# A change to a kernel

A Trainium2 kernel in Tile for eight cores. Each change is traced through the code before it is run; then its result is given, and at the end why.

## The inputs

From the reference program:

~~~python
kernel_name = 'mk_xattn_seq_d2_seqx_r4_e73dd4'
~~~

The reference program's inputs, by name, type and shape, before any split over the cores:

~~~text
x: bfloat16 [64, 128, 320]
ctx_768: bfloat16 [64, 128, 192]
L0_xattn_Wq: bfloat16 [320, 320]
L0_xattn_Wk: bfloat16 [192, 320]
L0_xattn_Wv: bfloat16 [192, 320]
L0_xattn_Wq_ca: bfloat16 [4, 320]
L0_xattn_Wk_ca: bfloat16 [192, 320]
L0_xattn_Wv_ca: bfloat16 [192, 320]
L0_xattn_Wout: bfloat16 [320, 320]
L0_xattn_b_out: bfloat16 [320]
L1_xattn_n1_g: bfloat16 [320]
L1_xattn_n1_b: bfloat16 [320]
L1_xattn_q1: bfloat16 [320, 320]
L1_xattn_k1: bfloat16 [320, 320]
L1_xattn_v1: bfloat16 [320, 320]
L1_xattn_o1_w: bfloat16 [320, 320]
L1_xattn_o1_b: bfloat16 [320]
L1_xattn_n2_g: bfloat16 [320]
L1_xattn_n2_b: bfloat16 [320]
L1_xattn_q2: bfloat16 [320, 320]
L1_xattn_k2: bfloat16 [192, 320]
L1_xattn_v2: bfloat16 [192, 320]
L1_xattn_o2_w: bfloat16 [320, 320]
L1_xattn_o2_b: bfloat16 [320]
L1_xattn_n3_g: bfloat16 [320]
L1_xattn_n3_b: bfloat16 [320]
L1_xattn_ff_w1: bfloat16 [320, 2560]
L1_xattn_ff_b1: bfloat16 [2560]
L1_xattn_ff_w2: bfloat16 [1280, 320]
L1_xattn_ff_b2: bfloat16 [320]
~~~

## The kernel

This version passes the check below.

~~~python
import concourse.bass as bass
import concourse.tile as tile
from concourse import mybir
from contextlib import ExitStack
F32 = mybir.dt.float32
BF = mybir.dt.bfloat16
AF = mybir.ActivationFunctionType
OP = mybir.AluOpType
AX = mybir.AxisListType
NB = 8
D = 320
DP = 384
C = 192
CP = 256
K3 = (0, 1, 2)
K2 = (0, 1)
SC0 = 40.0 ** -0.5
SC1 = 16.0 ** -0.5
RLO = 1e-30
RHI = 1e30
def input_shard_spec():
    ax = ("core_a", "core_b", "hbm")
    return {"x": (ax, None, None), "ctx_768": (ax, None, None)}
def kernel(tc: tile.TileContext, ins: dict, outs: list) -> None:
    nc = tc.nc
    out = outs[0]
    ins = {k: v[tuple(slice(None) for _ in v.shape)] for k, v in ins.items()}
    es = ExitStack()
    with es:
        cp = es.enter_context(tc.tile_pool(name="const", bufs=1))
        wp = es.enter_context(tc.tile_pool(name="work", bufs=2))
        att = ExitStack()
        ap_ = att.enter_context(tc.tile_pool(name="attc", bufs=1))
        ps = es.enter_context(tc.psum_pool(name="ps", bufs=1))
        def mm_ps(shape, dt=F32, name="mm"):
            return ps.tile(shape, dt, name=name, tag="mm", bufs=4)
        def ev(eng, o, i):
            if eng == "v":
                nc.vector.tensor_copy(out=o, in_=i)
            elif eng == "s":
                nc.scalar.copy(out=o, in_=i)
            else:
                nc.gpsimd.tensor_copy(out=o, in_=i)
        xg, cg = [], []
        for g in range(2):
            xg.append(ap_.tile([128, 4, DP], BF, name=f"x_in{g}"))
            cg.append(ap_.tile([128, 4, CP], BF, name=f"c_in{g}"))
        def load_act(g):
            nc.sync.dma_start(out=cg[g][:, :, 0:C], in_=ins["ctx_768"][4 * g : 4 * g + 4].rearrange("b s d -> s b d"))
            nc.scalar.dma_start(out=xg[g][:, :, 0:D], in_=ins["x"][4 * g : 4 * g + 4].rearrange("b s d -> s b d"))
        def alloc_w(name, rows, cols, pad=0, pool=None):
            return (pool or ap_).tile([128, (rows + 127) // 128, cols + pad], BF, name="w_" + name)
        def load_w(t, name, rows, cols, e0, e1):
            full = rows // 128
            src = ins[name]
            e0.dma_start(out=t[:, 0:full, 0:cols], in_=src[0 : full * 128, :].rearrange("(c p) n -> p c n", p=128))
            rem = rows - full * 128
            if rem:
                e1.dma_start(out=t[0:rem, full, 0:cols], in_=src[full * 128 : rows, :])
        wq = wp.tile([128, 3, DP], BF, name="w_wq", tag="bq")
        wk = wp.tile([128, 2, D], BF, name="w_wk", tag="bk")
        wv = alloc_w("wv", C, D)
        wqca = ap_.tile([4, DP], BF, name="wqca")
        wkca = alloc_w("wkca", C, D, 64)
        wvca = alloc_w("wvca", C, D, 64)
        wout = alloc_w("wout", D, D)
        q1 = alloc_w("q1", D, D, 64)
        k1 = alloc_w("k1", D, D, 64)
        v1 = alloc_w("v1", D, D)
        o1 = alloc_w("o1", D, D)
        q2 = alloc_w("q2", D, D, 64)
        k2 = alloc_w("k2", C, D, 64)
        v2 = alloc_w("v2", C, D)
        o2 = alloc_w("o2", D, D)
        w1 = alloc_w("w1", D, 2560, pool=cp)
        w2 = alloc_w("w2", 1280, D, pool=cp)
        vecs = cp.tile([6, DP], BF, name="vecs")
        b2bc = cp.tile([128, D], BF, name="b2bc")
        ident = cp.tile([128, 128], BF, name="ident")
        nc.gpsimd.memset(ident[:], 1.0)
        nc.gpsimd.affine_select(out=ident[:], in_=ident[:], pattern=[[-1, 128]], compare_op=OP.is_equal,
                                fill=0.0, base=0, channel_multiplier=1)
        nc.vector.memset(cg[0][:, :, C:CP], 0.0)
        nc.vector.memset(xg[0][:, :, D:DP], 0.0)
        nc.vector.memset(wk[64:128, 1, :], 0.0)
        nc.vector.memset(wq[64:128, 2, :], 0.0)
        nc.vector.memset(wqca[:, D:DP], 0.0)
        nc.vector.memset(cg[1][:, :, C:CP], 0.0)
        nc.vector.memset(xg[1][:, :, D:DP], 0.0)
        for t in (wv, wkca, wvca, k2, v2):
            nc.vector.memset(t[64:128, 1, :], 0.0)
        nc.vector.memset(wq[:, :, D:DP], 0.0)
        for t in (wkca, wvca):
            nc.vector.memset(t[:, :, D:DP], 0.0)
        for t in (wout, q1, k1, v1, o1, q2, o2, w1):
            nc.vector.memset(t[64:128, 2, :], 0.0)
        nc.vector.memset(vecs[:, D:DP], 0.0)
        load_act(0)
        load_w(wk, "L0_xattn_Wk", C, D, nc.sync, nc.sync)
        load_w(wq, "L0_xattn_Wq", D, D, nc.scalar, nc.scalar)
        nc.scalar.dma_start(out=wqca[:, 0:D], in_=ins["L0_xattn_Wq_ca"])
        load_w(wv, "L0_xattn_Wv", C, D, nc.sync, nc.sync)
        load_act(1)
        load_w(wkca, "L0_xattn_Wk_ca", C, D, nc.sync, nc.sync)
        load_w(wvca, "L0_xattn_Wv_ca", C, D, nc.sync, nc.sync)
        load_w(wout, "L0_xattn_Wout", D, D, nc.sync, nc.sync)
        load_w(q1, "L1_xattn_q1", D, D, nc.sync, nc.sync)
        load_w(k1, "L1_xattn_k1", D, D, nc.sync, nc.sync)
        load_w(v1, "L1_xattn_v1", D, D, nc.sync, nc.sync)
        load_w(o1, "L1_xattn_o1_w", D, D, nc.sync, nc.sync)
        load_w(k2, "L1_xattn_k2", C, D, nc.sync, nc.sync)
        load_w(v2, "L1_xattn_v2", C, D, nc.sync, nc.sync)
        load_w(q2, "L1_xattn_q2", D, D, nc.sync, nc.sync)
        load_w(o2, "L1_xattn_o2_w", D, D, nc.sync, nc.sync)
        load_w(w1, "L1_xattn_ff_w1", D, 2560, nc.sync, nc.sync)
        load_w(w2, "L1_xattn_ff_w2", 1280, D, nc.sync, nc.sync)
        def load_small():
            nc.gpsimd.dma_start(out=wout[64:65, 2, 0:D], in_=ins["L0_xattn_b_out"].unsqueeze(0))
            for i, n in enumerate(["n1_g", "n1_b", "n2_g", "n2_b", "n3_g", "n3_b"]):
                nc.gpsimd.dma_start(out=vecs[i : i + 1, 0:D], in_=ins["L1_xattn_" + n].unsqueeze(0))
            nc.gpsimd.dma_start(out=o1[64:65, 2, 0:D], in_=ins["L1_xattn_o1_b"].unsqueeze(0))
            nc.gpsimd.dma_start(out=o2[64:65, 2, 0:D], in_=ins["L1_xattn_o2_b"].unsqueeze(0))
            nc.gpsimd.dma_start(out=w1[64:65, 2, :], in_=ins["L1_xattn_ff_b1"].unsqueeze(0))
            nc.gpsimd.dma_start(out=b2bc[:], in_=ins["L1_xattn_ff_b2"].unsqueeze(0).to_broadcast([128, D]))
        neghalf = cp.tile([128, 4], F32, name="neghalf")
        nc.vector.memset(neghalf[:], -0.5)
        sel4 = ap_.tile([128, 4], BF, name="sel4")
        nc.gpsimd.memset(sel4[:], 1.0)
        nc.gpsimd.affine_select(out=sel4[:], in_=sel4[:], pattern=[[-1, 4]], compare_op=OP.is_equal,
                                fill=0.0, base=-124, channel_multiplier=1)
        rsel = ap_.tile([128, 4, 4, 8, 4], BF, name="rsel")
        nc.vector.memset(rsel[:], 0.0)
        for b in range(4):
            nc.vector.tensor_copy(out=rsel[:, b, b], in_=sel4[:].unsqueeze(1).to_broadcast([128, 8, 4]))
        hmask = ap_.tile([128, 8], F32, name="hmask")
        hm4 = ap_.tile([128, 8, 4], F32, name="hm4")
        nc.gpsimd.memset(hm4[:], 1.0)
        nc.gpsimd.affine_select(out=hm4[:], in_=hm4[:], pattern=[[-4, 8], [-32, 4]], compare_op=OP.is_ge,
                                fill=0.0, base=0, channel_multiplier=1)
        nc.gpsimd.affine_select(out=hm4[:], in_=hm4[:], pattern=[[4, 8], [32, 4]], compare_op=OP.is_ge,
                                fill=0.0, base=3, channel_multiplier=-1)
        nc.vector.tensor_reduce(out=hmask[:], in_=hm4[:], op=OP.add, axis=AX.X)
        hm = ap_.tile([128, 3, 8], F32, name="hm")
        nc.gpsimd.memset(hm[:], 1.0)
        nc.gpsimd.affine_select(out=hm[:], in_=hm[:], pattern=[[128, 3], [-40, 8]], compare_op=OP.is_ge,
                                fill=0.0, base=0, channel_multiplier=1)
        nc.gpsimd.affine_select(out=hm[:], in_=hm[:], pattern=[[-128, 3], [40, 8]], compare_op=OP.is_ge,
                                fill=0.0, base=39, channel_multiplier=-1)
        par4 = ap_.tile([128, 4], F32, name="par4")
        nc.gpsimd.memset(par4[:], 1.0)
        nc.gpsimd.affine_select(out=par4[:], in_=par4[:], pattern=[[-32, 4]], compare_op=OP.is_ge,
                                fill=0.0, base=0, channel_multiplier=1)
        nc.gpsimd.affine_select(out=par4[:], in_=par4[:], pattern=[[32, 4]], compare_op=OP.is_ge,
                                fill=0.0, base=15, channel_multiplier=-1)
        par = ap_.tile([128, 2], F32, name="par")
        nc.vector.tensor_reduce(out=par[:, 0:1], in_=par4[:], op=OP.add, axis=AX.X)
        nc.vector.tensor_scalar(out=par[:, 1:2], in0=par[:, 0:1], scalar1=-1.0, scalar2=1.0, op0=OP.mult, op1=OP.add)
        va0 = [ap_.tile([128, 4, 8, 41], BF, name=f"va0_{g}") for g in range(2)]
        xa = [ap_.tile([128, 4, 8, 41], BF, name=f"xa_{g}") for g in range(2)]
        va1 = [ap_.tile([128, 4, 20, 17], BF, name=f"va1_{g}") for g in range(2)]
        va2 = [ap_.tile([128, 4, 20, 17], BF, name=f"va2_{g}") for g in range(2)]
        vwm = [ap_.tile([128, 4, D], BF, name=f"vwm_{g}") for g in range(2)]
        gts = [ap_.tile([128, 128], BF, name=f"gt_{g}") for g in range(2)]
        abuf = [ap_.tile([128, 4, DP], BF, name=f"a_{g}") for g in range(2)]
        lnh = [cp.tile([128, 4, DP], BF, name=f"lnh_{g}") for g in range(2)]
        yb = [cp.tile([128, 4, D], F32, name=f"y_{g}") for g in range(2)]
        hTs = [cp.tile([128, 3, 512], BF, name=f"h3T{g}") for g in range(2)]
        rcs = cp.tile([128, 2, 4, 56], F32, name="rcs")
        ones = cp.tile([128, 128], BF, name="ones")
        nc.vector.memset(ones[:], 1.0)
        for g in range(2):
            nc.vector.memset(xa[g][:, :, :, 40:41], 1.0)
            nc.vector.memset(va0[g][:, :, :, 40:41], 1.0)
            nc.vector.memset(vwm[g][:], 0.0)
            for t in (abuf[g], lnh[g]):
                nc.vector.memset(t[:, :, D:DP], 0.0)
                nc.vector.memset(t[:, :, D : D + 1], 1.0)
            nc.vector.memset(va1[g][:, :, :, 16:17], 1.0)
            nc.vector.memset(va2[g][:, :, :, 16:17], 1.0)
        def t3():
            return wp.tile([128, 3, 512], BF, name="T", tag="T3", bufs=3)
        def tr_b(src, dst, b, n, eng):
            p = mm_ps([128, n, 128], BF)
            for c in range(n):
                nc.tensor.transpose(p[:, c, :], src[:, b, 128 * c : 128 * c + 128], ident[:])
            ev(eng, dst[:, :, 128 * b : 128 * b + 128], p[:])
        def proj_T(w, ks, lo, src):
            p = mm_ps([128, 512])
            for c in ks:
                nc.tensor.matmul(p[:], lhsT=w[:, c, lo : lo + 128], rhs=src[:, c, :], start=(c == 0), stop=(c == ks[-1]))
            return p
        def proj_v(w, ks, src, dst, nh, dh, b, eng):
            p = mm_ps([128, D])
            for c in ks:
                nc.tensor.matmul(p[:], lhsT=src[:, c, 128 * b : 128 * b + 128], rhs=w[:, c, 0:D],
                                 start=(c == 0), stop=(c == ks[-1]))
            ev(eng, dst[:, b, :, 0:dh], p[:].rearrange("p (h d) -> p h d", h=nh))
        def s_tile():
            return ps.tile([128, 4, 512], F32, name="s", tag="s", bufs=1)
        exps = []
        def p_tile(long):
            return wp.tile([128, 4, 512], BF, name="pT", tag="pM" if long else "pT", bufs=2 if long else 3)
        def exp_tile(s, nk, scale, long=False):
            t = p_tile(long)
            exps.append(nc.scalar.activation(out=t[0:nk], in_=s[0:nk], func=AF.Exp, scale=scale))
            return t
        def safe_tile(groups, nk, scale, long=False):
            t = p_tile(long)
            for j, items in enumerate(groups):
                s = s_tile()[:, 0, :]
                for i, (q, k) in enumerate(items):
                    nc.tensor.matmul(s[:, 128 * i : 128 * i + nk], lhsT=q, rhs=k, start=True, stop=True)
                sv = s.rearrange("p (i k) -> p i k", i=4)[:, :, 0:nk]
                mx = wp.tile([128, 4], F32, name="smx", tag="smx")
                nc.vector.tensor_reduce(out=mx[:], in_=sv, op=OP.max, axis=AX.X)
                d = wp.tile([128, 4, 128], F32, name="sd", tag="sd")
                nc.vector.tensor_tensor(out=d[:, :, 0:nk], in0=sv, in1=mx[:].unsqueeze(2).to_broadcast([128, 4, nk]),
                                        op=OP.subtract)
                e = wp.tile([128, 4, 128], BF, name="se", tag="se", bufs=1)
                nc.scalar.activation(out=e[:, :, 0:nk], in_=d[:, :, 0:nk], func=AF.Exp, scale=scale)
                p = ps.tile([128, 4, 512], BF, name="sT", tag="s", bufs=1)[:, 0, :]
                for i in range(4):
                    nc.tensor.transpose(p[0:nk, 128 * i : 128 * i + 128], e[:, i, 0:nk], ident[:])
                nc.vector.tensor_copy(out=t[0:nk, j, :], in_=p[0:nk, :])
            return t
        def pv(slots, nk, va, b, nh, dh, dst, rc):
            o = ps.tile([128, nh, dh + 1], F32, name="pv", tag="mm", bufs=4)
            for h in range(nh):
                t, j, off = slots[(b, h)]
                nc.tensor.matmul(o[:, h, :], lhsT=t[0:nk, j, off : off + 128], rhs=va[0:nk, b, h, :], start=True, stop=True)
            nc.vector.reciprocal(out=rc, in_=o[:, :, dh])
            nc.vector.tensor_tensor(out=dst[:, b, 0:D].rearrange("p (h d) -> p h d", h=nh), in0=o[:, :, 0:dh],
                                    in1=rc.unsqueeze(2).to_broadcast([128, nh, dh]), op=OP.mult)
        def ln_b(g, b):
            y, h = yb[g][:, b, :], lnh[g]
            st = wp.tile([128, 6], F32, name="st", tag="st", bufs=8)
            mv = wp.tile([128, 2], F32, name="mv", tag="mv", bufs=8)
            rs = wp.tile([128, 1], F32, name="rs", tag="rs", bufs=8)
            nc.vector.bn_stats(out=st[:], in_=y)
            nc.vector.bn_aggr(out=mv[:], in_=st[:])
            ve = wp.tile([128, 1], F32, name="ve", tag="ve", bufs=8)
            nc.gpsimd.tensor_scalar(out=ve[:], in0=mv[:, 1:2], scalar1=1.0, scalar2=1e-5, op0=OP.mult, op1=OP.add)
            nc.gpsimd.tensor_tensor(out=rs[:], in0=ve[:], in1=neghalf[:, 0:1], op=OP.pow)
            nc.vector.tensor_scalar(out=h[:, b, 0:D], in0=y, scalar1=mv[:, 0:1], scalar2=rs[:, 0:1],
                                    op0=OP.subtract, op1=OP.mult)
        def ln3_tr(g, q):
            p = mm_ps([128, 3, 2, 128], BF)
            for e in range(2):
                for c in range(3):
                    nc.tensor.transpose(p[:, c, e, :], lnh[g][:, 2 * q + e, 128 * c : 128 * c + 128], ident[:])
            for c in range(3):
                dst = hTs[g][:, c, 256 * q : 256 * q + 256].rearrange("p (e s) -> p e s", e=2)
                if c == 1:
                    nc.vector.tensor_scalar(out=dst, in0=p[:, c], scalar1=gv[:, c, 4:5], scalar2=gv[:, c, 5:6],
                                            op0=OP.mult, op1=OP.add)
                else:
                    nc.scalar.activation(out=dst, in_=p[:, c], func=AF.Identity, scale=gv[:, c, 4:5], bias=gv[:, c, 5:6])
        def ln_tr(g, b):
            tr_b(lnh[g], hTs[g], b, 3, "s")
        def outproj_b(g, b, aT, w, resid, extra=None):
            p = mm_ps([128, D])
            for c in K3:
                nc.tensor.matmul(p[:], lhsT=aT[:, c, 128 * b : 128 * b + 128], rhs=w[:, c, 0:D],
                                 start=(c == 0), stop=(c == 2 and extra is None))
            if extra is not None:
                nc.tensor.matmul(p[:], lhsT=extra[0][:], rhs=extra[1][:, b, :], start=False, stop=True)
            nc.vector.tensor_tensor(out=yb[g][:, b, :], in0=p[:], in1=resid[:, b, 0:D], op=OP.add)
            ln_b(g, b)
        wqp = ap_.tile([128, 3, 8, 64], BF, name="wqp")
        wkp = ap_.tile([128, 2, 8, 64], BF, name="wkp")
        nc.gpsimd.memset(wkp[:, :, :, 40:64], 0.0)
        nc.gpsimd.memset(wqp[:, :, :, 40:64], 0.0)
        for c in K2:
            nc.vector.tensor_copy(out=wkp[:, c, :, 0:40], in_=wk[:, c, :].rearrange("p (h d) -> p h d", h=8))
        for c in K3:
            nc.vector.tensor_copy(out=wqp[:, c, :, 0:40], in_=wq[:, c, 0:D].rearrange("p (h d) -> p h d", h=8))
        wqpv = wqp[:].rearrange("p c h d -> p c (h d)")
        wkpv = wkp[:].rearrange("p c h d -> p c (h d)")
        wqcab = ap_.tile([128, 3, 4, 8, 4], BF, name="wqcab")
        wqT = ap_.tile([128, 3, DP], BF, name="wqT")
        def prep_l0():
            tp = mm_ps([128, 3, 4], BF)
            for c in K3:
                nc.tensor.transpose(tp[:, c, :], wqca[:, 128 * c : 128 * c + 128], ident[0:4, 0:4])
            for c in K3:
                nc.vector.tensor_tensor(out=wqcab[:, c],
                                        in0=tp[:, c, :].unsqueeze(1).unsqueeze(1).to_broadcast([128, 4, 8, 4]),
                                        in1=hm[:, c, :].unsqueeze(1).unsqueeze(3).to_broadcast([128, 4, 8, 4]), op=OP.mult)
            for c in K3:
                tp = mm_ps([128, DP], BF)
                for c2 in K3:
                    nc.tensor.transpose(tp[:, 128 * c2 : 128 * c2 + 128], wq[:, c2, 128 * c : 128 * c + 128], ident[:])
                ev("v", wqT[:, c, :], tp[:])
        gv = cp.tile([128, 3, 6], F32, name="gv")
        bcol = ap_.tile([128, 2, 3, 128], BF, name="bcol")
        def prep_vecs():
            nc.vector.memset(bcol[:], 0.0)
            tp = mm_ps([128, 3, 6], BF)
            for c in K3:
                nc.tensor.transpose(tp[:, c, :], vecs[:, 128 * c : 128 * c + 128], ident[0:6, 0:6])
            ev("v", gv[:], tp[:])
            nc.vector.memset(gv[64:65, 2, 4:5], 1.0)
            for i in range(2):
                ev("v", bcol[:, i, :, 64], tp[:, :, 2 * i + 1])
        def dup3(w, ks):
            for c in ks:
                nc.vector.tensor_copy(out=w[:, c, 320:384], in_=w[:, c, 256:320])
        def fold(w, li, n, bias=True, off=0):
            sl = slice(off, off + n)
            if bias:
                p = mm_ps([128, 512])
                for c in K3:
                    nc.tensor.matmul(p[:, 0:n], lhsT=bcol[:, li, c, :], rhs=w[:, c, sl], start=(c == 0),
                                     stop=(c == 2))
                ev("v", w[64:128, 2, sl], p[64:128, 0:n])
            for c in K3:
                r = 64 if c == 2 else 128
                nc.gpsimd.tensor_scalar(out=w[0:r, c, sl], in0=w[0:r, c, sl], scalar1=gv[0:r, c, 2 * li : 2 * li + 1],
                                        scalar2=0.0, op0=OP.mult, op1=OP.add)
        st0 = {}
        def l0_front(g, first=True):
            x, ct = xg[g], cg[g]
            ctxT = wp.tile([128, 2, 512], BF, name="ctxT", tag="T2")
            xT = t3()
            qT = wp.tile([128, 4, 512], BF, name="qT0", tag="bq")
            kT = wp.tile([128, 4, 512], BF, name="kT0", tag="bk")
            for b in range(4):
                tr_b(ct, ctxT, b, 2, "sv"[b % 2])
                tr_b(x, xT, b, 3, "vs"[b % 2])
                yield 0.6
            for b in range(4):
                nc.gpsimd.tensor_copy(out=xa[g][:, b, :, 0:40], in_=x[:, b, 0:D].rearrange("p (h d) -> p h d", h=8))
            casel = wp.tile([128, 4, 64, 2], BF, name="casel", tag="casel", bufs=1)
            nc.gpsimd.tensor_copy(out=casel[:], in_=ct[:, :, 0:C].rearrange("p b (k e) -> p b k e", e=3)[:, :, :, 0:2])
            nc.gpsimd.tensor_copy(out=casel[:, :, 63, 1:2], in_=ct[:, :, 191:192])
            if g == 0 and first:
                prep_l0()
                yield 1.0
            cap = mm_ps([128, 128])
            for b in range(4):
                nc.tensor.matmul(cap[:], lhsT=rsel[:, b].rearrange("p b h t -> p (b h t)"),
                                 rhs=casel[:, b].rearrange("p k e -> p (k e)"), start=(b == 0), stop=(b == 3))
            caexp = wp.tile([128, 8, 128], BF, name="caexp", tag="caexp")
            nc.vector.tensor_tensor(out=caexp[:], in0=cap[:].unsqueeze(1).to_broadcast([128, 8, 128]),
                                    in1=hmask[:].unsqueeze(2).to_broadcast([128, 8, 128]), op=OP.mult)
            gp = mm_ps([128, 512])
            for c in K3:
                nc.tensor.matmul(gp[:], lhsT=wqcab[:, c].rearrange("p b h t -> p (b h t)"), rhs=xT[:, c, :],
                                 start=(c == 0), stop=(c == 2))
            for b in range(4):
                ev("v", gts[g][32 * b : 32 * b + 32, :], gp[32 * b : 32 * b + 32, 128 * b : 128 * b + 128])
            yield 1.2
            for m in range(4):
                ev("v" if m % 2 else "s", kT[:, m, :], proj_T(wkpv, K2, 128 * m, ctxT)[:])
                ev("s" if m % 2 else "v", qT[:, m, :], proj_T(wqpv, K3, 128 * m, xT)[:])
                yield 1.4
            for b in range(4):
                proj_v(wv, K2, ctxT, va0[g], 8, 40, b, "vs"[b % 2])
                yield 0.35
            cax = ctxT[:].rearrange("p c (b s) -> p c b s", b=4)[:, :, :, 124:128]
            kb = wp.tile([128, 3, 4, 8, 4], BF, name="kb", tag="kb", bufs=1)
            vb = wp.tile([128, 3, 4, 8, 4], BF, name="vb", tag="vb", bufs=1)
            for w, dst in ((wkca, kb), (wvca, vb)):
                p = mm_ps([128, 3, 16])
                for m in K3:
                    for c in K2:
                        nc.tensor.matmul(p[:, m, :], lhsT=w[:, c, 128 * m : 128 * m + 128], rhs=cax[:, c],
                                         start=(c == 0), stop=(c == 1))
                for m in K3:
                    nc.vector.tensor_tensor(
                        out=dst[:, m],
                        in0=p[:, m, :].rearrange("p (b t) -> p b t", b=4).unsqueeze(2).to_broadcast([128, 4, 8, 4]),
                        in1=hm[:, m, :].unsqueeze(1).unsqueeze(3).to_broadcast([128, 4, 8, 4]), op=OP.mult)
                yield 0.4
            mp = mm_ps([128, 3, 128])
            for m in K3:
                for c in K3:
                    nc.tensor.matmul(mp[:, m, :], lhsT=wqT[:, c, 128 * m : 128 * m + 128],
                                     rhs=kb[:, c].rearrange("p b h t -> p (b h t)"), start=(c == 0), stop=(c == 2))
            msb = wp.tile([128, 3, 128], BF, name="msb", tag="msb")
            ev("v", msb[:], mp[:])
            vp = mm_ps([128, D])
            for c in K3:
                nc.tensor.matmul(vp[:], lhsT=vb[:, c].rearrange("p b h t -> p (b h t)"), rhs=wout[:, c, :],
                                 start=(c == 0), stop=(c == 2))
            for b in range(4):
                ev("v", vwm[g][32 * b : 32 * b + 32, b, :], vp[32 * b : 32 * b + 32, :])
            yield 1.0
            st0[g] = (ctxT, qT, kT, caexp, msb)
        def l0_attn(g, safe=False):
            _, qT, kT, caexp, msb = st0[g]
            a1, a0 = lnh[g], abuf[g]
            a1T, a0T = t3(), t3()
            ca, sl0 = {}, {}
            def ca_round(hh):
                rows = [slice(32 * b, 32 * b + 32) for b in range(4)]
                if safe:
                    t = safe_tile([[(caexp[r, 4 * hh + k, :], gts[g][r, :]) for k in range(4)] for r in rows], 128, SC0)
                else:
                    s = s_tile()
                    for b, r in enumerate(rows):
                        nc.tensor.matmul(s[:, b, :], lhsT=gts[g][r, :],
                                         rhs=caexp[r, 4 * hh : 4 * hh + 4, :].rearrange("p h k -> p (h k)"),
                                         start=True, stop=True)
                    t = exp_tile(s, 128, SC0)
                for b in range(4):
                    for k in range(4):
                        ca[(b, 4 * hh + k)] = (t, b, 128 * k)
            def scores(q):
                def op(e, j, k):
                    cols = slice(128 * (2 * q + e), 128 * (2 * q + e) + 128)
                    keys = slice(128 * (2 * q + e), 128 * (2 * q + e) + 124)
                    rows = slice(64 * j, 64 * j + 64)
                    return qT[rows, k, cols], kT[rows, k, keys]
                if safe:
                    t = safe_tile([[op(e, j, k) for k in range(4)] for e in range(2) for j in range(2)], 124, SC0)
                else:
                    s = s_tile()
                    for e in range(2):
                        for k in range(4):
                            for j in range(2):
                                qq, kk = op(e, j, k)
                                nc.tensor.matmul(s[0:124, 2 * e + j, 128 * k : 128 * k + 128], lhsT=kk, rhs=qq,
                                                 start=True, stop=True)
                    t = exp_tile(s, 124, SC0)
                for e in range(2):
                    for j in range(2):
                        for k in range(4):
                            sl0[(2 * q + e, 2 * k + j)] = (t, 2 * e + j, 128 * k)
            ca_round(0)
            yield 0.6
            ca_round(1)
            yield 0.6
            for i in range(11):
                if i in (0, 2):
                    scores(i // 2)
                if 1 <= i <= 4:
                    tr_b(a1, a1T, i - 1, 3, "s")
                yield 0.7
                if i < 4:
                    pv(ca, 128, xa[g], i, 8, 40, a1, rcs[:, g, i, 0:8])
                if 2 <= i <= 5:
                    tr_b(a0, a0T, i - 2, 3, "s")
                yield 0.6
                if 1 <= i <= 4:
                    pv(sl0, 124, va0[g], i - 1, 8, 40, a0, rcs[:, g, i - 1, 8:16])
                if i == 5:
                    s3 = mm_ps([128, 128])
                    for b in range(4):
                        for c in K3:
                            nc.tensor.matmul(s3[:, 32 * b : 32 * b + 32], lhsT=a1T[:, c, 128 * b : 128 * b + 128],
                                             rhs=msb[:, c, 32 * b : 32 * b + 32], start=(c == 0), stop=(c == 2))
                    mx = wp.tile([128, 32], F32, name="mx3", tag="mx3")
                    s3v = s3[:].rearrange("p (n t) -> p n t", t=4)
                    nc.vector.tensor_reduce(out=mx[:], in_=s3v, op=OP.max, axis=AX.X)
                    e3 = wp.tile([128, 32, 4], F32, name="e3", tag="e3")
                    nc.vector.tensor_tensor(out=e3[:], in0=s3v, in1=mx[:].unsqueeze(2).to_broadcast([128, 32, 4]),
                                            op=OP.subtract)
                    nc.scalar.activation(out=e3[:], in_=e3[:], func=AF.Exp, scale=SC0)
                    sm = wp.tile([128, 32], F32, name="sm3", tag="sm3")
                    nc.vector.tensor_reduce(out=sm[:], in_=e3[:], op=OP.add, axis=AX.X)
                    nc.vector.reciprocal(out=sm[:], in_=sm[:])
                    p3 = wp.tile([128, 128], BF, name="p3", tag="p3")
                    nc.vector.tensor_tensor(out=p3[:].rearrange("p (n t) -> p n t", t=4), in0=e3[:],
                                            in1=sm[:].unsqueeze(2).to_broadcast([128, 32, 4]), op=OP.mult)
                if i == 6:
                    tp3 = mm_ps([128, 128], BF)
                    nc.tensor.transpose(tp3[:], p3[:], ident[:])
                    p3T = wp.tile([128, 128], BF, name="p3T", tag="p3T")
                    ev("v", p3T[:], tp3[:])
                if 6 <= i <= 9:
                    outproj_b(g, i - 6, a0T, wout, xg[g], extra=(p3T, vwm[g]))
                if 7 <= i <= 10:
                    ln_tr(g, i - 7)
                yield 0.6
        def l1_attn(g, wq_, wk_, wv_, wo_, ctx, va, ro, safe=False):
            hT = hTs[g]
            kin, ks = (st0[g][0], K2) if ctx else (hT, K3)
            qm = wp.tile([128, 2, 3, 4, 128], BF, name="qm", tag="bq")
            kt = wp.tile([128, 3, 512], BF, name="kt", tag="bk")
            def qproj(m):
                p = proj_T(wq_, K3, 128 * m, hT)
                pv4 = p[:].rearrange("p (b s) -> p b s", b=4)
                nc.scalar.mul(out=qm[:, 0, m], in_=pv4, mul=par[:, 0:1])
                nc.vector.tensor_scalar(out=qm[:, 1, m], in0=pv4, scalar1=par[:, 1:2], scalar2=None, op0=OP.mult)
            def kproj(m):
                ev("s", kt[:, m, :], proj_T(wk_, ks, 128 * m, kin)[:])
            def vproj(b):
                proj_v(wv_, ks, kin, va, 20, 16, b, "vs"[b % 2])
            if ctx:
                for m in (2, 0, 1):
                    kproj(m)
                    yield 0.6
                for b in range(4):
                    vproj(b)
                    yield 0.4
                for m in (2, 0, 1):
                    qproj(m)
                    yield 0.8
            else:
                for m in (2, 0, 1):
                    qproj(m)
                    yield 0.8
                    kproj(m)
                    yield 0.8
                for b in range(4):
                    vproj(b)
                    yield 0.5
            slots = {}
            def round_(items, long=False):
                if safe:
                    t = safe_tile([[(qm[32 * j : 32 * j + 32, e, m, b, :], kt[32 * j : 32 * j + 32, m, 128 * b : 128 * b + 128])
                                    for b, m in items[j] for e in range(2)] for j in range(4)], 128, SC1, long)
                else:
                    s = s_tile()
                    for i in range(2):
                        for j in range(4):
                            b, m = items[j][i]
                            nc.tensor.matmul(s[:, j, 256 * i : 256 * i + 256],
                                             lhsT=kt[32 * j : 32 * j + 32, m, 128 * b : 128 * b + 128],
                                             rhs=qm[32 * j : 32 * j + 32, :, m, b, :], start=True, stop=True)
                    t = exp_tile(s, 128, SC1, long)
                for j in range(4):
                    for i in range(2):
                        b, m = items[j][i]
                        hb = 8 * m + 2 * (j if m < 2 else j % 2)
                        slots[(b, hb)] = (t, j, 256 * i)
                        slots[(b, hb + 1)] = (t, j, 256 * i + 128)
            round_([[(0, 2), (1, 2)], [(0, 2), (1, 2)], [(2, 2), (3, 2)], [(2, 2), (3, 2)]], long=True)
            yield 1.0
            a = abuf[g]
            aT = t3()
            for i in range(7):
                if i < 4:
                    round_([[(i, 0), (i, 1)] for _ in range(4)])
                if 2 <= i <= 5:
                    tr_b(a, aT, i - 2, 3, "v")
                yield 0.8
                if 1 <= i <= 4:
                    pv(slots, 128, va, i - 1, 20, 16, a, rcs[:, g, i - 1, ro : ro + 20])
                yield 0.6
                if 2 <= i <= 5:
                    outproj_b(g, i - 2, aT, wo_, yb[g])
                if ctx:
                    if i in (4, 6):
                        ln3_tr(g, i // 2 - 2)
                elif 3 <= i <= 6:
                    ln_tr(g, i - 3)
                yield 0.9
        def chain(g, safe=False):
            yield from l0_front(g, first=not safe)
            yield from l0_attn(g, safe)
            yield from l1_attn(g, q1, k1, v1, o1, False, va1[g], 16, safe)
            yield from l1_attn(g, q2, k2, v2, o2, True, va2[g], 36, safe)
        def prep1():
            load_small()
            prep_vecs()
            yield 1.0
            dup3(k1, K3)
            dup3(q1, K3)
            for w in (q1, v1):
                fold(w, 0, w.shape[2])
                yield 1.0
            fold(k1, 0, DP, bias=False)
            yield 1.0
        def prep2():
            dup3(q2, K3)
            dup3(k2, K2)
            fold(q2, 1, DP)
            yield 1.0
        def weave(gens):
            live = [list(x) for x in gens]
            while live:
                cur = min(live, key=lambda x: x[0])
                try:
                    cur[0] += next(cur[1])
                except StopIteration:
                    live.remove(cur)
        weave([(0.0, chain(0)), (8.0, chain(1)), (9.0, prep1()), (14.0, prep2())])
        def ff_tiles():
            return [wp.tile([128, 512], BF, name="ff", tag="ff", bufs=10) for _ in range(10)]
        def ff1(g, lo, hi, f, after=()):
            hT, n = hTs[g], hi - lo
            for m in range(10):
                pg = mm_ps([128, 512])
                for c in K3:
                    nc.tensor.matmul(pg[:, 0:n], lhsT=w1[:, c, 1280 + 128 * m : 1408 + 128 * m], rhs=hT[:, c, lo:hi],
                                     start=(c == 0), stop=(c == 2))
                gl = wp.tile([128, 512], F32, name="gl", tag="sd")
                act = nc.scalar.activation(out=gl[:, 0:n], in_=pg[:, 0:n], func=AF.Gelu)
                for e in after:
                    tc.add_manual_dep(act.ins, e.ins.name,
                                      mybir.DependencyInfo(mybir.DependencyClass.NoSync, mybir.DependencyReason.DATA),
                                      reason="one activation table after the other")
                pa = mm_ps([128, 512])
                for c in K3:
                    nc.tensor.matmul(pa[:, 0:n], lhsT=w1[:, c, 128 * m : 128 * m + 128], rhs=hT[:, c, lo:hi],
                                     start=(c == 0), stop=(c == 2))
                nc.vector.tensor_tensor(out=f[m][:, lo:hi], in0=pa[:, 0:n], in1=gl[:, 0:n], op=OP.mult)
        f0 = ff_tiles()
        ff1(0, 0, 512, f0, after=exps[-3:])
        cnt = cp.tile([128, 2], F32, name="cnt")
        cntb = cp.tile([128, 2], BF, name="cntb")
        tot = ps.tile([128, 1], F32, name="tot", tag="mm", bufs=4)
        for g in range(2):
            r = rcs[:, g].rearrange("p b h -> p (b h)")
            ok = wp.tile([128, 224], F32, name="ok", tag="ok", bufs=1)
            nc.vector.tensor_scalar(out=ok[:], in0=r, scalar1=RLO, scalar2=None, op0=OP.is_ge)
            nc.vector.scalar_tensor_tensor(out=ok[:], in0=r, scalar=RHI, in1=ok[:], op0=OP.is_le, op1=OP.mult)
            nc.vector.tensor_reduce(out=cnt[:, g : g + 1], in_=ok[:], op=OP.add, axis=AX.X)
            nc.vector.tensor_copy(out=cntb[:, g : g + 1], in_=cnt[:, g : g + 1])
            nc.tensor.matmul(tot[:], lhsT=ones[:], rhs=cntb[:, g : g + 1], start=(g == 0), stop=(g == 1))
        badi = cp.tile([1, 1], mybir.dt.int32, name="badi")
        nc.vector.tensor_scalar(out=badi[:], in0=tot[0:1, :], scalar1=128.0 * 448.0, scalar2=None, op0=OP.is_lt)
        bad = nc.values_load(badi[0:1, 0:1], min_val=0, max_val=1)
        with tc.If(bad > 0, preferred_fallthrough_block=False):
            for g in range(2):
                for _ in chain(g, safe=True):
                    pass
            ff1(0, 0, 512, f0)
        att.close()
        fp = es.enter_context(tc.tile_pool(name="ffp", bufs=1))
        res = fp.tile([128, NB, D], BF, name="res")
        pieces = [(0, 2), (2, 4), (4, 6), (6, 7), (7, 8)]
        every = [fp.tile([128, 8, hi - lo, D], BF, name=f"every{lo}") for lo, hi in pieces]
        outv = out[:, :, :].rearrange("(r b) s d -> b s r d", b=NB)
        for g in range(2):
            for b in range(4):
                nc.gpsimd.tensor_tensor(out=yb[g][:, b, :], in0=yb[g][:, b, :], in1=b2bc[:], op=OP.add)
        with tc.collective(replica_groups=[list(range(8))], shared_outs=[e[:] for e in every], sems=len(pieces)) as cc:
            def ff2(i, f):
                g, b = divmod(i, 4)
                p = mm_ps([128, D])
                for m in range(10):
                    nc.tensor.matmul(p[:], lhsT=f[m][:, 128 * b : 128 * b + 128], rhs=w2[:, m, :],
                                     start=(m == 0), stop=(m == 9))
                nc.vector.tensor_tensor(out=res[:, i, :], in0=p[:], in1=yb[g][:, b, :], op=OP.add)
                for k, (lo, hi) in enumerate(pieces):
                    if i == hi - 1:
                        inc = cc.remote_dma_broadcast_einops(
                            every[k][:].rearrange("p r b d -> p r (b d)"),
                            res[:, lo:hi, :].rearrange("p b d -> p (b d)"),
                            remote_sem=cc.sems[k], repeat="R p f -> S p R f")
                        cc.wait_inc(cc.sems[k], inc, acquire=[every[k][:]])
                        for j in range(lo, hi):
                            nc.sync.dma_start(out=outv[j], in_=every[k][:, :, j - lo, :])
            for b in range(4):
                ff2(b, f0)
            f1 = ff_tiles()
            for q in range(2):
                ff1(1, 256 * q, 256 * q + 256, f1)
                for b in range(2):
                    ff2(4 + 2 * q + b, f1)
~~~

## The check

Each version is built for the chip and then run in the instruction-level simulator with its race detector on. The run must end, and the outputs must be finite and agree with the reference within bounds. A version can fail by a data race, a semaphore race, a deadlock, NaN or inf, wrong values, a read of memory that it has not written, or a refusal by the build. The simulator fills memory that was never written with NaN and refuses most reads of bytes that still belong to an earlier tile. Tile gives a tile its slot at its first write; tiles of one tag take their slots in the order in which the code first writes them, while other ready work may be reordered; a deadlock over slots is found when the kernel is built. The race detector takes semaphore waits and drains, with what follows from them, as order. Queue order serves between TensorE's matmuls and transposes, except in the row-tile case below; on another engine it does not order a compute instruction's write after an earlier compute instruction's read, whatever the distance. It also counts as data races, when nothing orders them, two engines on one PSUM bank and 32-partition quadrant, reads included; two matmuls from different row tiles of one tiling mode into one bank and quadrant; and two Pool instructions in which different Q7 cores both read or both write the same 16 partitions, the cores being counted from each operand's start partition. A wait on an engine's compute instruction covers its earlier compute instructions. Most reads of SBUF or PSUM bytes last written under another tensor's name are refused, padding included.

## Change 1, to the kernel above

~~~diff
--- before.py
+++ after.py
@@ -155,10 +155,6 @@
         par = ap_.tile([128, 2], F32, name="par")
         nc.vector.tensor_reduce(out=par[:, 0:1], in_=par4[:], op=OP.add, axis=AX.X)
         nc.vector.tensor_scalar(out=par[:, 1:2], in0=par[:, 0:1], scalar1=-1.0, scalar2=1.0, op0=OP.mult, op1=OP.add)
-        va0 = [ap_.tile([128, 4, 8, 41], BF, name=f"va0_{g}") for g in range(2)]
-        xa = [ap_.tile([128, 4, 8, 41], BF, name=f"xa_{g}") for g in range(2)]
-        va1 = [ap_.tile([128, 4, 20, 17], BF, name=f"va1_{g}") for g in range(2)]
-        va2 = [ap_.tile([128, 4, 20, 17], BF, name=f"va2_{g}") for g in range(2)]
         vwm = [ap_.tile([128, 4, D], BF, name=f"vwm_{g}") for g in range(2)]
         gts = [ap_.tile([128, 128], BF, name=f"gt_{g}") for g in range(2)]
         abuf = [ap_.tile([128, 4, DP], BF, name=f"a_{g}") for g in range(2)]
@@ -169,14 +165,14 @@
         ones = cp.tile([128, 128], BF, name="ones")
         nc.vector.memset(ones[:], 1.0)
         for g in range(2):
-            nc.vector.memset(xa[g][:, :, :, 40:41], 1.0)
-            nc.vector.memset(va0[g][:, :, :, 40:41], 1.0)
             nc.vector.memset(vwm[g][:], 0.0)
             for t in (abuf[g], lnh[g]):
                 nc.vector.memset(t[:, :, D:DP], 0.0)
                 nc.vector.memset(t[:, :, D : D + 1], 1.0)
-            nc.vector.memset(va1[g][:, :, :, 16:17], 1.0)
-            nc.vector.memset(va2[g][:, :, :, 16:17], 1.0)
+        def va_tile(name, tag, nh, dh):
+            t = ap_.tile([128, 4, nh, dh + 1], BF, name=name, tag=tag, bufs=2)
+            nc.gpsimd.memset(t[:, :, :, dh : dh + 1], 1.0)
+            return t
         def t3():
             return wp.tile([128, 3, 512], BF, name="T", tag="T3", bufs=3)
         def tr_b(src, dst, b, n, eng):
@@ -199,7 +195,7 @@
             return ps.tile([128, 4, 512], F32, name="s", tag="s", bufs=1)
         exps = []
         def p_tile(long):
-            return wp.tile([128, 4, 512], BF, name="pT", tag="pM" if long else "pT", bufs=2 if long else 3)
+            return wp.tile([128, 4, 512], BF, name="pT", tag="pM" if long else "pT", bufs=2 if long else 5)
         def exp_tile(s, nk, scale, long=False):
             t = p_tile(long)
             exps.append(nc.scalar.activation(out=t[0:nk], in_=s[0:nk], func=AF.Exp, scale=scale))
@@ -207,7 +203,7 @@
         def safe_tile(groups, nk, scale, long=False):
             t = p_tile(long)
             for j, items in enumerate(groups):
-                s = s_tile()[:, 0, :]
+                s = mm_ps([128, 512], name="s")[:]
                 for i, (q, k) in enumerate(items):
                     nc.tensor.matmul(s[:, 128 * i : 128 * i + nk], lhsT=q, rhs=k, start=True, stop=True)
                 sv = s.rearrange("p (i k) -> p i k", i=4)[:, :, 0:nk]
@@ -218,7 +214,7 @@
                                         op=OP.subtract)
                 e = wp.tile([128, 4, 128], BF, name="se", tag="se", bufs=1)
                 nc.scalar.activation(out=e[:, :, 0:nk], in_=d[:, :, 0:nk], func=AF.Exp, scale=scale)
-                p = ps.tile([128, 4, 512], BF, name="sT", tag="s", bufs=1)[:, 0, :]
+                p = mm_ps([128, 512], BF, name="sT")[:]
                 for i in range(4):
                     nc.tensor.transpose(p[0:nk, 128 * i : 128 * i + 128], e[:, i, 0:nk], ident[:])
                 nc.vector.tensor_copy(out=t[0:nk, j, :], in_=p[0:nk, :])
@@ -320,6 +316,7 @@
         st0 = {}
         def l0_front(g, first=True):
             x, ct = xg[g], cg[g]
+            xa, va0 = va_tile("xa", "vaB", 8, 40), va_tile("va0", "vaA", 8, 40)
             ctxT = wp.tile([128, 2, 512], BF, name="ctxT", tag="T2")
             xT = t3()
             qT = wp.tile([128, 4, 512], BF, name="qT0", tag="bq")
@@ -329,7 +326,7 @@
                 tr_b(x, xT, b, 3, "vs"[b % 2])
                 yield 0.6
             for b in range(4):
-                nc.gpsimd.tensor_copy(out=xa[g][:, b, :, 0:40], in_=x[:, b, 0:D].rearrange("p (h d) -> p h d", h=8))
+                nc.gpsimd.tensor_copy(out=xa[:, b, :, 0:40], in_=x[:, b, 0:D].rearrange("p (h d) -> p h d", h=8))
             casel = wp.tile([128, 4, 64, 2], BF, name="casel", tag="casel", bufs=1)
             nc.gpsimd.tensor_copy(out=casel[:], in_=ct[:, :, 0:C].rearrange("p b (k e) -> p b k e", e=3)[:, :, :, 0:2])
             nc.gpsimd.tensor_copy(out=casel[:, :, 63, 1:2], in_=ct[:, :, 191:192])
@@ -355,7 +352,7 @@
                 ev("s" if m % 2 else "v", qT[:, m, :], proj_T(wqpv, K3, 128 * m, xT)[:])
                 yield 1.4
             for b in range(4):
-                proj_v(wv, K2, ctxT, va0[g], 8, 40, b, "vs"[b % 2])
+                proj_v(wv, K2, ctxT, va0, 8, 40, b, "vs"[b % 2])
                 yield 0.35
             cax = ctxT[:].rearrange("p c (b s) -> p c b s", b=4)[:, :, :, 124:128]
             kb = wp.tile([128, 3, 4, 8, 4], BF, name="kb", tag="kb", bufs=1)
@@ -386,9 +383,9 @@
             for b in range(4):
                 ev("v", vwm[g][32 * b : 32 * b + 32, b, :], vp[32 * b : 32 * b + 32, :])
             yield 1.0
-            st0[g] = (ctxT, qT, kT, caexp, msb)
+            st0[g] = (ctxT, qT, kT, caexp, msb, xa, va0)
         def l0_attn(g, safe=False):
-            _, qT, kT, caexp, msb = st0[g]
+            _, qT, kT, caexp, msb, xa, va0 = st0[g]
             a1, a0 = lnh[g], abuf[g]
             a1T, a0T = t3(), t3()
             ca, sl0 = {}, {}
@@ -438,12 +435,12 @@
                     tr_b(a1, a1T, i - 1, 3, "s")
                 yield 0.7
                 if i < 4:
-                    pv(ca, 128, xa[g], i, 8, 40, a1, rcs[:, g, i, 0:8])
+                    pv(ca, 128, xa, i, 8, 40, a1, rcs[:, g, i, 0:8])
                 if 2 <= i <= 5:
                     tr_b(a0, a0T, i - 2, 3, "s")
                 yield 0.6
                 if 1 <= i <= 4:
-                    pv(sl0, 124, va0[g], i - 1, 8, 40, a0, rcs[:, g, i - 1, 8:16])
+                    pv(sl0, 124, va0, i - 1, 8, 40, a0, rcs[:, g, i - 1, 8:16])
                 if i == 5:
                     s3 = mm_ps([128, 128])
                     for b in range(4):
@@ -473,7 +470,8 @@
                 if 7 <= i <= 10:
                     ln_tr(g, i - 7)
                 yield 0.6
-        def l1_attn(g, wq_, wk_, wv_, wo_, ctx, va, ro, safe=False):
+        def l1_attn(g, wq_, wk_, wv_, wo_, ctx, ro, safe=False):
+            va = va_tile("va1", "vaA" if ctx else "vaB", 20, 16)
             hT = hTs[g]
             kin, ks = (st0[g][0], K2) if ctx else (hT, K3)
             qm = wp.tile([128, 2, 3, 4, 128], BF, name="qm", tag="bq")
@@ -550,8 +548,8 @@
         def chain(g, safe=False):
             yield from l0_front(g, first=not safe)
             yield from l0_attn(g, safe)
-            yield from l1_attn(g, q1, k1, v1, o1, False, va1[g], 16, safe)
-            yield from l1_attn(g, q2, k2, v2, o2, True, va2[g], 36, safe)
+            yield from l1_attn(g, q1, k1, v1, o1, False, 16, safe)
+            yield from l1_attn(g, q2, k2, v2, o2, True, 36, safe)
         def prep1():
             load_small()
             prep_vecs()
@@ -579,26 +577,30 @@
         weave([(0.0, chain(0)), (8.0, chain(1)), (9.0, prep1()), (14.0, prep2())])
         def ff_tiles():
             return [wp.tile([128, 512], BF, name="ff", tag="ff", bufs=10) for _ in range(10)]
-        def ff1(g, lo, hi, f, after=()):
-            hT, n = hTs[g], hi - lo
-            for m in range(10):
+        def ff1_mm(p, col, g, lo, hi):
+            for c in K3:
+                nc.tensor.matmul(p, lhsT=w1[:, c, col : col + 128], rhs=hTs[g][:, c, lo:hi], start=(c == 0), stop=(c == 2))
+        def ff1_gelu(pg, n, after=()):
+            gl = wp.tile([128, 512], F32, name="gl", tag="sd")
+            act = nc.scalar.activation(out=gl[:, 0:n], in_=pg, func=AF.Gelu)
+            for e in after:
+                tc.add_manual_dep(act.ins, e.ins.name,
+                                  mybir.DependencyInfo(mybir.DependencyClass.NoSync, mybir.DependencyReason.DATA),
+                                  reason="one activation table after the other")
+            return gl
+        def ff1(g, lo, hi, f, ms=range(10), after=()):
+            n = hi - lo
+            for m in ms:
                 pg = mm_ps([128, 512])
-                for c in K3:
-                    nc.tensor.matmul(pg[:, 0:n], lhsT=w1[:, c, 1280 + 128 * m : 1408 + 128 * m], rhs=hT[:, c, lo:hi],
-                                     start=(c == 0), stop=(c == 2))
-                gl = wp.tile([128, 512], F32, name="gl", tag="sd")
-                act = nc.scalar.activation(out=gl[:, 0:n], in_=pg[:, 0:n], func=AF.Gelu)
-                for e in after:
-                    tc.add_manual_dep(act.ins, e.ins.name,
-                                      mybir.DependencyInfo(mybir.DependencyClass.NoSync, mybir.DependencyReason.DATA),
-                                      reason="one activation table after the other")
+                ff1_mm(pg[:, 0:n], 1280 + 128 * m, g, lo, hi)
+                gl = ff1_gelu(pg[:, 0:n], n, after)
                 pa = mm_ps([128, 512])
-                for c in K3:
-                    nc.tensor.matmul(pa[:, 0:n], lhsT=w1[:, c, 128 * m : 128 * m + 128], rhs=hT[:, c, lo:hi],
-                                     start=(c == 0), stop=(c == 2))
+                ff1_mm(pa[:, 0:n], 128 * m, g, lo, hi)
                 nc.vector.tensor_tensor(out=f[m][:, lo:hi], in0=pa[:, 0:n], in1=gl[:, 0:n], op=OP.mult)
-        f0 = ff_tiles()
-        ff1(0, 0, 512, f0, after=exps[-3:])
+        def ff1_ahead(t):
+            for i in range(2):
+                ff1_mm(t[:, 2 * i, :], 1280 + 128 * (8 + i), 0, 0, 512)
+                ff1_mm(t[:, 2 * i + 1, :], 128 * (8 + i), 0, 0, 512)
         cnt = cp.tile([128, 2], F32, name="cnt")
         cntb = cp.tile([128, 2], BF, name="cntb")
         tot = ps.tile([128, 1], F32, name="tot", tag="mm", bufs=4)
@@ -612,12 +614,21 @@
             nc.tensor.matmul(tot[:], lhsT=ones[:], rhs=cntb[:, g : g + 1], start=(g == 0), stop=(g == 1))
         badi = cp.tile([1, 1], mybir.dt.int32, name="badi")
         nc.vector.tensor_scalar(out=badi[:], in0=tot[0:1, :], scalar1=128.0 * 448.0, scalar2=None, op0=OP.is_lt)
+        f0 = ff_tiles()
+        ff1(0, 0, 512, f0, range(3), after=exps[-3:])
         bad = nc.values_load(badi[0:1, 0:1], min_val=0, max_val=1)
-        with tc.If(bad > 0, preferred_fallthrough_block=False):
+        ff1(0, 0, 512, f0, range(3, 8))
+        last = s_tile()
+        ff1_ahead(last)
+        with tc.If(bad > 0, preferred_fallthrough_block=True):
             for g in range(2):
                 for _ in chain(g, safe=True):
                     pass
-            ff1(0, 0, 512, f0)
+            ff1(0, 0, 512, f0, range(8))
+            ff1_ahead(last)
+        for i in range(2):
+            gl = ff1_gelu(last[:, 2 * i, :], 512)
+            nc.vector.tensor_tensor(out=f0[8 + i][:], in0=last[:, 2 * i + 1, :], in1=gl[:], op=OP.mult)
         att.close()
         fp = es.enter_context(tc.tile_pool(name="ffp", bufs=1))
         res = fp.tile([128, NB, D], BF, name="res")
~~~

### Trace

1. The hunks in order.
 - The lists `va0`, `xa`, `va1`, `va2` (eight `attc` tiles) go, with their Vector memsets of the ones column.
 - `va_tile` arrives: tags `vaA` and `vaB`, `bufs=2`, ones column by a Pool memset.
 - `pT` goes from 3 to 5 buffers.
 - `safe_tile` takes `s` and `sT` from PSUM tag `mm` instead of `s`.
 - `l0_front`, `l0_attn` and `l1_attn` pass the new tiles, and `chain` drops the argument; `st0[g]` grows to seven entries.
 - `ff1` is split into `ff1_mm`, `ff1_gelu`, `ff1(…, ms, after)` and `ff1_ahead`.
 - The count and `badi` move ahead of all of `ff1`; `values_load` sits after m = 0..2; m = 8, 9 go into `last`, an `s` tile, and are finished after the If.
 - `preferred_fallthrough_block` becomes True.

2. Names. Does any reader of a removed name survive? `pv(ca, 128, xa, …)` and `pv(sl0, 124, va0, …)` use locals unpacked from `st0[g]`. `proj_v(wv, …, va0, …)` and the copy into `xa[:, b, …]` use locals of `l0_front`. `l1_attn` makes its own `va`; both calls drop that argument, so `ro` gets 16 and 36. `st0[g][0]` is still `ctxT`. The late call `ff1(1, 256 * q, 256 * q + 256, f1)` leaves `ms=range(10)`. All names resolve.

3. Bytes of the new va tiles. `pv` reads `va[0:nk, b, h, :]`, dh+1 columns. Column dh comes from `nc.gpsimd.memset(t[:, :, :, dh : dh + 1], 1.0)`; columns 0..dh-1 of `xa` come from the four Pool copies, and those of `va0` and the L1 tile from four `proj_v` evacuations on 128 partitions. A tag mixes [4,8,41] (2624 B) with [4,20,17] (2720 B): could old bytes be read? Each tile rewrites every byte that it reads under its own name, so no stale byte is met. The Pool memset and the Pool copies start at partition 0, so each Q7 core stays on its own 16 partitions.

4. Slots of `vaB`, two in number. Chain 0 first writes xa(0) at time 0 and chain 1 writes xa(1) at 8. The front takes 2.4+1.0+1.2+5.6+1.4+0.8+1.0 = 13.4 and the attention 1.2 + 11·1.9 = 22.1, so va1(0) is written near 35.5 in code order. It takes xa(0)'s slot, whose last reader is `pv(ca…)` at i = 3, earlier in code. Then va1(1) takes xa(1)'s.
 `vaA` has va0(0), va0(1), then the ctx tiles near 59 and 67; va0(0)'s last reader is i = 4 of `l0_attn(0)`, long before. Could the Pool memset block Pool work that its release needs? The release hangs on work written earlier, so no cycle forms. In the If, chain 0 runs whole and then chain 1: xa, va1, xa, va1, each again behind its reader.

5. Space. Removed: 4·2624 + 4·2720 = 21376 B. Added: 4·2720 = 10880 B, and `pT` 2·4096 = 8192 B, 19072 in all. The total falls by 2304 B while `attc` is open. After `att.close()`, `ffp` needs 5120 + 8·8·320·2 = 46080 B where `attc` held more: the printed weights, inputs and helpers add up to about 55 KB besides the va tiles. The peak does not rise.

6. PSUM. `s` is 4·512·4 B, four banks; `mm` is four one-bank slots; eight in all, as before. `last` holds the single `s` slot from `ff1_ahead(last)` until after the If. Does the If body ask for `s`? With `safe=True`, `ca_round`, `scores` and `round_` all go to `safe_tile`, which now uses `mm_ps([128, 512], name="s")` and `mm_ps([128, 512], BF, name="sT")`; `s_tile()` stands only in their else branches. So nothing inside waits on `last`. Had `safe_tile` kept the tag, that would have been a cycle.

7. `safe_tile` in `mm`. Per j: `s` is written by four matmuls, read by the maximum and the subtract, then `p` takes four transposes and one copy. At most two of four slots are live per pass and no outer `mm` tile is held over a round. Row tiles: within one j all matmuls use the same rows (32b, 64j or 32j). The next j gets another tile; a reused slot waits for Vector's read of the old tile, so two row tiles never meet in a bank unordered. Columns 124..127 of each block stay unwritten when nk = 124, and `sv` stops at nk.

8. The moved count. `ok` reads `rcs[:, g]`, columns 0:8, 8:16, 16:36, 36:56, all filled by `pv` in `weave`, before it in code. `tot` now precedes the first `pg` in `mm` order; its matmuls wait on chain 1's reciprocals, also earlier in code. 4·56 = 224 per group and 448 per partition still match `128.0 * 448.0`; 224 is exact in bf16. `badi` is written once, before `values_load`, and never again, so the register cannot go stale.

9. Gelu order. m = 0..2 carry `after=exps[-3:]`; m = 3..7 carry none. Could a Gelu run under the Exp table? The Trainium skill, on ScalarE activation tables, says that a compiler pass puts a load before every activation that needs one, so order costs time only. The dependency points backward on the same engine and closes no loop.

10. `last` by hand. i = 0: banks 0 and 1 get columns 1280+1024 and 1024; i = 1: banks 2 and 3 get 1280+1152 and 1152. The If repeats this with the recomputed `hTs[0]`, after `ff1(…, range(8))` rewrites f0[0..7]. After the If, Gelu reads bank 0 (then 2) and Vector multiplies bank 1 (then 3) by `gl` into f0[8] and f0[9]. Scalar and Vector are in different banks. Vector has only one PSUM input, which is legal.

11. `ff` slots: f0[0..7] before the If, f0[8..9] after it, then f1's ten, each behind ff2's last read of the old tile; ten slots, in code order. f0[8..9] are written on both paths before `ff2`. `gl` shares `sd` (two buffers) with `d`, with all earlier holders finished.

12. `preferred_fallthrough_block=True`: the page material does not define the flag; by its name it chooses the layout of the branch, and nothing printed ties it to a result.

13. Weighing. No fault was found. The riskiest access is the read of `last` after the If, a tile written on two paths and holding the only `s` slot; `s = mm_ps([128, 512], name="s")[:]` closes the slot question, and `ff1_ahead(last)` at the end of the If closes the value question. What remains is unseen builder handling of a PSUM tile alive across the If. The version is expected to pass.

Verdict before the run: it passes the check (chance of passing: 85 in 100).

### Result

The version passed the check.

## Why change 1 passed

A near version deadlocked:

~~~text
concourse.bass_interp.DeadlockException: Deadlock detected!
Tile pT_2972 (needed by I-2989, InstTensorCopy from kernel.py::224) is waiting for a slot of tag 'pT' (without tag= or offset=, a tile's tag is its name) of pool 'work' (bufs=3); all of that tag's slots are held by pT_2727, pT_2796, pT_2865.
Tile mm_3041 (needed by I-3042, InstMatmult from kernel.py::185) is waiting for a slot of tag 'mm' (without tag= or offset=, a tile's tag is its name) of pool 'ps' (bufs=4); all of that tag's slots are held by sT_2984, sT_3001, sT_3018, sT_3035.
If the tiles on a line above must be live at the same time, raise bufs= for their tag or give some of them another tag.
[cut]
~~~

From that version to this one (the hunks that bear on the fault; 7 others are left out):

~~~diff
--- before.py
+++ after.py
@@ -156,8 +156,4 @@
         nc.vector.tensor_reduce(out=par[:, 0:1], in_=par4[:], op=OP.add, axis=AX.X)
         nc.vector.tensor_scalar(out=par[:, 1:2], in0=par[:, 0:1], scalar1=-1.0, scalar2=1.0, op0=OP.mult, op1=OP.add)
-        va0 = [ap_.tile([128, 4, 8, 41], BF, name=f"va0_{g}") for g in range(2)]
-        xa = [ap_.tile([128, 4, 8, 41], BF, name=f"xa_{g}") for g in range(2)]
-        va1 = [ap_.tile([128, 4, 20, 17], BF, name=f"va1_{g}") for g in range(2)]
-        va2 = [ap_.tile([128, 4, 20, 17], BF, name=f"va2_{g}") for g in range(2)]
         vwm = [ap_.tile([128, 4, D], BF, name=f"vwm_{g}") for g in range(2)]
         gts = [ap_.tile([128, 128], BF, name=f"gt_{g}") for g in range(2)]
@@ -170,12 +166,12 @@
         nc.vector.memset(ones[:], 1.0)
         for g in range(2):
-            nc.vector.memset(xa[g][:, :, :, 40:41], 1.0)
-            nc.vector.memset(va0[g][:, :, :, 40:41], 1.0)
             nc.vector.memset(vwm[g][:], 0.0)
             for t in (abuf[g], lnh[g]):
                 nc.vector.memset(t[:, :, D:DP], 0.0)
                 nc.vector.memset(t[:, :, D : D + 1], 1.0)
-            nc.vector.memset(va1[g][:, :, :, 16:17], 1.0)
-            nc.vector.memset(va2[g][:, :, :, 16:17], 1.0)
+        def va_tile(name, tag, nh, dh):
+            t = ap_.tile([128, 4, nh, dh + 1], BF, name=name, tag=tag, bufs=2)
+            nc.gpsimd.memset(t[:, :, :, dh : dh + 1], 1.0)
+            return t
         def t3():
             return wp.tile([128, 3, 512], BF, name="T", tag="T3", bufs=3)
@@ -200,5 +196,5 @@
         exps = []
         def p_tile(long):
-            return wp.tile([128, 4, 512], BF, name="pT", tag="pM" if long else "pT", bufs=2 if long else 3)
+            return wp.tile([128, 4, 512], BF, name="pT", tag="pM" if long else "pT", bufs=2 if long else 5)
         def exp_tile(s, nk, scale, long=False):
             t = p_tile(long)
~~~

The easiest place to break is the safe path in the If. `safe_tile` now takes `s` and `sT` from PSUM tag `mm`, the tag of `pv` and `tr_b`, and copies each `sT` into `t` from `p_tile`. In `l0_attn`, both `ca_round` tiles are read up to `i` = 3. `scores(0)` is read up to `pv(sl0, …)` at `i` = 2. `scores(1)` is written at the head of `i` = 2, so four `pT` tiles are live.

With `bufs=3`, as in the near version, the fourth `pT` (pT_2972) waits on pT_2727, pT_2796 and pT_2865, likely the two `ca_round` tiles and `scores(0)`. Its four `sT` tiles cannot be copied out and hold all four `mm` slots. The next `mm` user, mm_3041, is by its printed location the transpose in `tr_b`. The `pv` calls that would free a `pT` come later in the order of tag `mm`, so the cycle closes.

`bufs=2 if long else 5` gives the fourth tile a slot. The deciding rule, that tiles of one tag are first written in code order, comes from the check's text; the full slots come from the message. Dropping the va lists and using `va_tile` saves 10496 bytes against 8192 added, which likely pays for the buffers. The earlier kernel had three `pT` slots too, but its `s` and `sT` used tag `s`, leaving `mm` free for `pv`.

On a chip. No chip run of this version is shown, and a pass in the simulator leaves that open.

The trace in hindsight. The forecast was right, but the deciding risk was not traced. Step 6 rightly found that nothing in the If asks for tag `s`; step 7 counted `mm` within one pass only and did not ask what happens when the copy into `t` has no slot. Step 5 used the growth of `pT` as bytes alone. Step 13 is false in "What remains is unseen builder handling of a PSUM tile alive across the If": the depth of `pT` also remained, four live tiles against five slots. The pass settles the slot doubt for the build, and that about `last` for the build and for the branch that the simulator's run took, which is not shown. Step 12 rested on a guess about the flag. The sums 35.5, 2304 and 46080 of steps 4 and 5 recount correctly. The 67 of step 4 comes out at 66.4, because chain 1 skips the 1.0 yielded after `prep_l0()`; no order of tiles changes by it.

To carry over. When a change moves scratch tiles onto a PSUM tag shared with the consumers, count the destination tiles live at once: if the destination lacks a slot, uncopied scratch can fill the shared tag ahead of the consumers that would free it.
